# Two layers: rotary attention with experts, linear attention with LoRA gates

A Trainium2 kernel in raw Bass, and a series of changes to it. Each change is traced through the code, then its result is given.

The kernel runs four blocks of 512 rows, and SP, Pool, PE, ACT and DVE each have an instruction stream of their own, ordered only by semaphores. The first layer's attention is a loop over 128 halves (`HALVES`): PE makes scores, ACT's `exps` writes `probs`, PE sums the values into `ps[6]`, and ACT's `outputs` copies each of the 16 groups to `OU`. Side work is placed by the list `slots`: rotated queries and keys are split into three BF16 parts and stored by SP through `parts_dram`, and each group's maxima are split in the same way and loaded by `load_max` into rows of `QS`. A second loop runs the experts with further side work from `beside`, and `layer2` finishes the linear attention and the gated LoRA layer. Counts such as `split_done`, `parts_st`, `maxp_done`, `maxrow_ld`, `exp_done` and `pv_done` tell each engine when a buffer is ready or free.

## The inputs

The reference program's inputs, by name, type and shape:

~~~text
L0_attn_x: float32 [4, 512, 128]
L0_attn_W_qkv: float32 [128, 384]
L0_attn_b_qkv: float32 [384]
L0_attn_W_out: float32 [128, 128]
L0_attn_b_out: float32 [128]
L0_ffn_w_gate: float32 [16, 128]
L0_ffn_w1_e: float32 [16, 64, 128]
L0_ffn_w3_e: float32 [16, 64, 128]
L0_ffn_w2_e: float32 [16, 128, 64]
L0_ffn_w1_s: float32 [128, 128]
L0_ffn_w3_s: float32 [128, 128]
L0_ffn_w2_s: float32 [128, 128]
L1_attn_Wq: float32 [128, 128]
L1_attn_bq: float32 [128]
L1_attn_Wk: float32 [128, 128]
L1_attn_bk: float32 [128]
L1_attn_Wv: float32 [128, 128]
L1_attn_bv: float32 [128]
L1_attn_Wo: float32 [128, 128]
L1_attn_bo: float32 [128]
L1_attn_random_matrix: float32 [8, 32]
L1_ffn_W: float32 [128, 128]
L1_ffn_b: float32 [128]
L1_ffn_R: float32 [8, 128]
L1_ffn_A: float32 [8, 16, 128]
L1_ffn_B: float32 [8, 128, 16]
~~~

## The kernel

This version passes the check below. Parts that the changes do not touch are left out, as marked.

~~~python
from contextlib import ExitStack
import numpy as np
import concourse.bass as bass
from concourse import mybir
P = 128
F32 = mybir.dt.float32
BF16 = mybir.dt.bfloat16
ALU = mybir.AluOpType
ACT = mybir.ActivationFunctionType
X = mybir.AxisListType.X
NB, T, D = 4, 512, 128
NT = T // P
H, DH = 16, 8
HG = 4
NG = H // HG
GROUPS = NB * NG
KROW = 96
AHEAD = 2 * HG * NT + 4
E0, F0, EP = 16, 64, 8
E1, R1 = 8, 16
M1 = 32
KVW = HG * DH + HG
LN_EPS = 1e-5
TWO_ONES = float(np.array([0x3F803F80], np.uint32).view(np.float32)[0])
EARLY = dict(w_kq=4 * D, b_rope=4, cos=T, sin=T, w_v=D, ident=P, bv_row=D)
LATE = dict(w_out=D, bout_row=D, wg=E0, w1=E0 * F0, w3=E0 * F0, w2=EP * D, w1s=D, w3s=D, w2s=D, reset16=NT * E0,
            wqT=D, wkT=D, wv1=D, wo1=D, rbd=H * M1, bq_col=1, bk_rep=P, bv1_row=D, bo1_row=D, mask=KVW,
            lr=E1, la=E1 * R1, lw=D, lb=D, lb_row=D, reset8=NT * E1)
def columns(widths):
    at, out = 0, {}
    for name, n in widths.items():
        out[name] = (at, at + n)
        at += n
    return out, at
EARLY_AT, EARLY_N = columns(EARLY)
LATE_AT, LATE_N = columns(LATE)
def program(nc, x_in, xT_in, early_in, late_in, sel_in, identb_in, parts_dram, out):
    with ExitStack() as ctx:
        def sb(name, shape, dt=F32):
            return ctx.enter_context(nc.sbuf_tensor(name, shape, dt))
        def sem(name):
            return ctx.enter_context(nc.semaphore(name))
# ... lines 43 to 54 left out
        QS = [sb(f"QS{i}", [P, H, T], BF16) for i in range(2)]
        KS = [sb(f"KS{i}", [P, H, T], BF16) for i in range(2)]
        VA = [sb(f"VA{i}", [P, NT, H, 32]) for i in range(2)]
        probs = sb("probs", [P, 2, HG, T])
        OU = sb("OU", [P, 2, NG, T])
# ... lines 60 to 80 left out
        KVB = sb("KVB", [P, NG, KVW])
# ... lines 82 to 91 left out
        QF = A1.rearrange("p (i c t) -> p i c t", i=2, c=NT)
        KF = B1[:, 0:4 * T].rearrange("p (n f) -> p n f", n=NT)
# ... lines 94 to 96 left out
        psum = ctx.enter_context(nc.psum_tensor("psum", [P, 8, 512], F32))
# ... lines 98 to 123 left out
        MISC = 7
        HALVES = GROUPS * NT * 2
        PAIRS = EP + 1
        last = NB - 1
        prologue = [("rope", b, m) for b in range(2) for m in range(4)] + [("val", 0, 0), ("max", 0, 0)]
        slots = [[] for _ in range(HALVES)]
        for b in range(NB):
            w = 32 * b
            for g in range(4):
                if 4 * b + g + 1 < GROUPS:
                    slots[max(0, w + 8 * g - 2)].append(("max", 4 * b + g + 1, 0))
            if b + 1 < NB:
                slots[max(1, w - 1)].append(("stacks", b + 1, 0))
                slots[w + 13].append(("val", b + 1, 0))
            if b + 2 < NB:
                for m, at in enumerate((8, 10, 16, 18)):
                    slots[w + at].append(("rope", b + 2, m))
            if b:
                for i, at in enumerate((1, 3, 5, 9)):
                    slots[w + at].append(("heads", b - 1, i))
                for kind, at in (("attnT", 12), ("proj", 15), ("norm", 24), ("resT", 26)):
                    slots[w + at].append((kind, b - 1, 0))
        for at, kind, b in ((1, "gate", 0), (16, "combine", 0), (17, "gate", 1), (31, "combine", 1)):
            slots[32 * last + at].append((kind, b, 0))
        beside = [[] for _ in range(NB * PAIRS)]
        for at, kind, b, i in ((1, "heads", 3, 0), (1, "heads", 3, 1), (2, "heads", 3, 2), (2, "heads", 3, 3),
                               (3, "attnT", 3, 0), (7, "proj", 3, 0), (8, "norm", 3, 0),
                               (9, "resT", 3, 0), (9, "chunk", 0, 0), (11, "norm1", 0, 0), (12, "x2T", 0, 0), (12, "gate", 2, 0),
                               (13, "wR", 0, 0), (14, "wR", 0, 1), (15, "qb", 0, 0), (17, "combine", 2, 0), (17, "kb", 0, 0),
                               (18, "chunk", 1, 0), (20, "norm1", 1, 0), (21, "x2T", 1, 0), (21, "gate", 3, 0),
                               (26, "combine", 3, 0), (27, "chunk", 2, 0), (29, "norm1", 2, 0), (30, "x2T", 2, 0)):
            beside[at].append((kind, b, i))
        def front(b):
            return ([("K", b, c) for c in range(4)] + [("V", b, 0)] + [("Q", b, c) for c in range(4)]
                    + [("KV", b, 0), ("O", b, 0), ("O", b, 1)])
        def back(b):
            return [(k, b, 0) for k in ("AT", "Y1", "norm2", "x3T", "lg", "ghT", "Y2", "norm3")]
        f0 = front(0)
        layer2 = ([("chunk", last, 0)] + f0[:3] + [("norm1", last, 0)] + f0[3:5] + [("x2T", last, 0)] + f0[5:])
        for b in range(1, NB):
            f, k = front(b), back(b - 1)
# ... lines 165 to 200 left out
        def bank_of(u):
            return ps[turn[u][0]]
        def wait_free(eng, u):
            bank, n = turn[u]
            if n:
                eng.wait_ge(*read_out(uses[bank][n - 1]))
        def wait_full(eng, u):
            bank, n = turn[u]
            eng.wait_ge(ps_full[bank], n + 1 - sum(v[0] == "y_e" for v in uses[bank][:n]))
        def fullness(u):
            return ps_full[turn[u][0]]
        def wide(stack, first, end):
            return stack[first:end, :, :].rearrange("p h t -> p (h t)").bitcast(F32)
        block = ctx.enter_context(nc.Block())
        @block.sync
        def _(sp):
# ... lines 217 to 221 left out
            def store_parts(b):
                for i in range(2):
                    sp.wait_ge(split_done[i], 3 * (b + 1))
                    sp.dma_start(parts_dram[b, i].rearrange("p r t -> r p t"), parts[:, i, :, :]).then_inc(parts_st[i], 16)
            def load_stacks(b, h0, h1, done):
                for i in range(2):
# ... lines 228 to 239 left out
            def load_max(G):
                sp.wait_ge(maxp_done, G + 1)
                if G >= 2:
                    sp.wait_ge(maxrow_ld[G % 2], 48 * (G // 2))
                g = G % NG
                for i in range(3):
                    dst = QS[(G // NG) % 2][KROW + i:KROW + i + 1, HG * g:HG * (g + 1), :]
                    sp.dma_start(dst.rearrange("i h (q t) -> i (h q) t", q=NT), maxp[:, G % 2, i, :])\
                        .then_inc(maxrow_ld[G % 2], 16)
            store_parts(0)
            sp.wait_ge(init_dve, 2)
            sp.wait_ge(init_pool, 1)
            load_stacks(0, 0, HG, qk_first)
            load_stacks(0, HG, H, qk_ld[0])
            sp.dma_start(xT[:, 2 * T:], xT_in[:, 2 * T:]).then_inc(x_ld, 16)
            load_max(0)
            store_parts(1)
            sp.dma_start(res[:, :, :], x_in.rearrange("(n p) d -> p n d", p=P)).then_inc(res_ld, 16)
            for w in range(HALVES):
                for kind, a, m in slots[w]:
                    if kind == "max":
                        load_max(a)
                    if kind == "rope" and m == 3:
                        store_parts(a)
                    if kind == "stacks":
                        if a >= 2:
                            sp.wait_ge(s_full, 32 * (a - 1))
                        else:
                            sp.wait_ge(init_pool, 2)
                        load_stacks(a, 0, H, qk_ld[a % 2])
                if w == 7:
                    sp.dma_start(late[:, :], late_in).then_inc(late_ld, 16)
                    sp.dma_start(sel[:, :, :], sel_in).then_inc(late_ld, 16)
                    sp.dma_start(identb[:, :], identb_in).then_inc(late_ld, 16)
            sp.wait_ge(kb_done, 1)
# ... lines 275 to 280 left out
            sp.wait_ge(stored, 16 * NB)
        @block.gpsimd
        def _(pool):
            n = [0]
            def link(ins):
                n[0] += 1
                ins.then_inc(pool_chain, 1)
                pool.wait_ge(pool_chain, n[0])
            def tt(o, a, b, op):
                return nc.gpsimd.tensor_tensor(out=o, in0=a, in1=b, op=op)
            def rope_split(b, i):
                v = rot[:, 2 * i, :]
                pool.wait_ge(rot_done, 4 * (b - 1) + 2 * i + 2)
                pool.wait_ge(parts_st[i], 16 * b)
                link(tt(v, v, c_["cos"], ALU.mult))
                link(tt(rot[:, 2 * i + 1, :], rot[:, 2 * i + 1, :], c_["sin"], ALU.mult))
                link(tt(v, v, rot[:, 2 * i + 1, :], ALU.add))
                for p in range(3):
                    if p < 2:
                        nc.gpsimd.tensor_scalar(parts[:, i, p, :], v, 1.0, None, ALU.mult).then_inc(split_done[i], 1)
                        pool.wait_ge(split_done[i], 3 * b + p + 1)
                    if p == 0:
                        link(tt(v, v, parts[:, i, 0, :], ALU.subtract))
                    if p == 1:
                        tt(parts[:, i, 2, :], v, parts[:, i, 1, :], ALU.subtract).then_inc(split_done[i], 1)
            def max_split(G):
                pool.wait_ge(maxT_done, G + 1)
                if G >= 2:
                    pool.wait_ge(maxrow_ld[G % 2], 48 * (G // 2))
                v = maxT[:, G % 2, :]
                o = maxp[:, G % 2, :, :]
                link(nc.gpsimd.tensor_scalar(o[:, 0, :], v, 1.0, None, ALU.mult))
                link(tt(v, v, o[:, 0, :], ALU.subtract))
                link(nc.gpsimd.tensor_scalar(o[:, 1, :], v, 1.0, None, ALU.mult))
                tt(o[:, 2, :], v, o[:, 1, :], ALU.subtract).then_inc(maxp_done, 1)
            def deviation(k, b):
                pool.wait_ge(stat_done[k], b + 1)
                link(nc.gpsimd.tensor_scalar(var[:, b, :], mv[:, b, :, 1], LN_EPS, None, ALU.add))
                tt(rstd[:, b, :], var[:, b, :], minus_half[:, :], ALU.pow).then_inc(rstd_done[k], 1)
            def add_row(name, b):
                v = res[:, b * NT:(b + 1) * NT, :]
                tt(v, v, c_[name].unsqueeze(1).to_broadcast([P, NT, D]), ALU.add).then_inc(bias_done, 1)
            def beside_pool(kind, a, m):
                if kind == "rope" and m % 2 == 1 and a:
                    rope_split(a, m // 2)
                if kind == "max":
                    max_split(a)
                if kind == "norm":
                    deviation(0, a)
                if kind == "norm1":
                    deviation(1, a)
                if kind == "norm2":
                    deviation(2, a)
                if kind == "norm3":
                    deviation(3, a)
                if kind == "x2T":
                    pool.wait_ge(resT_done, NB + a + 1)
                    add_row("bo1_row", a)
                if kind == "x3T":
                    pool.wait_ge(resT_done, 2 * NB + a + 1)
                    add_row("lb_row", a)
                if kind == "Q":
                    i = 4 * a + m
                    pool.wait_ge(expq_done, i + 1)
                    if i >= 2:
                        pool.wait_ge(qf_done, i - 1)
                    nc.gpsimd.tensor_scalar(mq_[:, i % 2, :], eq_[:, i % 2, :], 1.0, None, ALU.min).then_inc(minq_done, 1)
            link(nc.gpsimd.memset(minus_half[:, :], -0.5))
            nc.gpsimd.memset(wide(KS[0], 64, KROW), 0.0).then_inc(init_pool, 1)
            pool.wait_ge(init_pool, 1)
            link(nc.gpsimd.memset(wide(QS[1], 64, KROW), 0.0))
            link(nc.gpsimd.memset(wide(KS[1], 64, KROW), 0.0))
            nc.gpsimd.memset(wide(KS[1], KROW, P), TWO_ONES).then_inc(init_pool, 1)
            pool.wait_ge(init_pool, 2)
            pool.wait_ge(table_ld, 16)
            beside_pool("rope", 1, 1)
            for i in range(2):
                link(nc.gpsimd.memset(VA[i][:, :, :, DH + 1:], 0.0))
                nc.gpsimd.memset(VA[i][:, :, :, DH:DH + 1], 1.0).then_inc(init_pool, 1)
                pool.wait_ge(init_pool, i + 3)
            beside_pool("max", 0, 0)
            beside_pool("rope", 1, 3)
            link(nc.gpsimd.memset(onesb[:, :], 1.0))
            nc.gpsimd.memset(V36[:, :, :, :], 1.0).then_inc(init_pool, 1)
            pool.wait_ge(init_pool, 5)
            for w in range(HALVES):
                for s in slots[w]:
                    beside_pool(*s)
                if w == 7:
                    pool.wait_ge(res_ld, 16)
                    pool.wait_ge(late_ld, 48)
                if w % 32 == 7:
                    add_row("bout_row", w // 32)
            for one in beside + [layer2]:
                for s in one:
                    beside_pool(*s)
        @block.tensor
        def _(pe):
            mm = nc.tensor.matmul
            tr = nc.tensor.transpose
            def scores_for_max(u):
                G, i = divmod(u, HG * NT)
                b, h, qt = G // NG, HG * (G % NG) + i // NT, i % NT
                if i == 0 and G == 0:
                    pe.wait_ge(qk_first, 64)
                if i == 0 and (G == 1 or G and G % NG == 0):
                    pe.wait_ge(qk_ld[b % 2], 64 * (b // 2 + 1))
                if u >= 2:
                    pe.wait_ge(sm_free, u - 1)
                mm(ps[4 + u % 2][:, :], QS[b % 2][0:KROW, h, qt * P:(qt + 1) * P], KS[b % 2][0:KROW, h, :],
                   start=True, stop=True).then_inc(sm_full, 1)
            def scores(w):
# ... lines 393 to 397 left out
                if kt == 0 and hf == 0:
                    pe.wait_ge(maxrow_ld[G % 2], 48 * (G // 2 + 1))
                if w >= 2:
                    pe.wait_ge(exp_done, w - 1)
# ... lines 402 to 406 left out
            def values(n, half):
# ... lines 408 to 410 left out
                if half == 0:
                    pe.wait_ge(exp_done, 2 * n + 2)
                    if n % (NG * NT) == 0:
                        pe.wait_ge(v_done, b + 1)
                        pe.wait_ge(init_pool, 4)
                    if kt == 0 and G:
                        pe.wait_ge(o_evac, G)
                for j in range(HG):
                    h = HG * (G % NG) + j
                    last_ = mm(ps[6][32 * j:32 * j + 32, q], VA[b % 2][:, kt, h, :], probs[:, n % 2, j, q],
                               start=(kt == 0 and half == 0), stop=(kt == NT - 1), tile_position=(0, 32 * j),
                               skip_group_check=True)
                if half:
                    last_.then_inc(pv_done, 1)
            def beside_pe(kind, b, m):
                if kind in ("norm", "norm1", "norm2", "norm3", "chunk", "stacks"):
                    return
                u = (kind, b, m)
                o = bank_of(u)
                def tile_of(t):
                    return xT[:, b * T + t * P:b * T + (t + 1) * P]
                def cols(t, n_=P):
                    return o[:, t * n_:(t + 1) * n_]
                if kind == "heads" and m == 0:
                    pe.wait_ge(o_evac, NG * (b + 1))
                if kind == "attnT":
                    pe.wait_ge(attn_done, NT * (b + 1))
                if kind == "AT":
# ... lines 439 to 449 left out
                if kind == "combine":
                    pe.wait_ge(cparts_done, b + 1)
                if kind == "K" and m == 0:
                    pe.wait_ge(resT_done, NB + b + 1)
                    pe.wait_ge(wr_done, 2)
# ... lines 455 to 553 left out
                def ahead(i):
                    u = AHEAD + 4 * n + i
                    if u < GROUPS * HG * NT:
                        scores_for_max(u)
# ... lines 558 to 571 left out
            def down(i):
# ... lines 573 to 583 left out
                last_.then_inc(down_done, 1)
            pe.wait_ge(exp_done, HALVES)
            pe.wait_ge(sm_free, GROUPS * HG * NT)
            for i in range(NB * PAIRS):
# ... lines 588 to 607 left out
        def _(act):
            fn = nc.scalar.activation
            def exps(w):
                n, hf = divmod(w, 2)
                act.wait_ge(s_full, w + 1)
                if n >= 2:
                    act.wait_ge(pv_done, n - 1)
                fn(probs[:, n % 2, 2 * hf:2 * hf + 2, :], psum[:, 2 * hf:2 * hf + 2, :], ACT.Exp,
                   scale=float(DH) ** -0.5).then_inc(exp_done, 1)
            def outputs(G):
                b = G // NG
                act.wait_ge(pv_done, NT * (G + 1))
                if b >= 2 and G % NG == 0:
                    wait_full(act, ("heads", b - 2, 3))
                fn(OU[:, b % 2, G % NG, :], ps[6][:, :], ACT.Copy).then_inc(o_evac, 1)
            def beside_act(kind, a, m):
                u = (kind, a, m)
                if kind == "rope" and a:
                    wait_full(act, u)
                    act.wait_ge(split_done[m // 2], 3 * a)
                    fn(rot[:, m, :], bank_of(u)[:, :], ACT.Identity, bias=c_["b_rope"][:, m:m + 1]).then_inc(rot_done, 1)
                if kind == "max":
                    wait_full(act, u)
                    if a >= 2:
                        act.wait_ge(maxp_done, a - 1)
                    fn(maxT[:, a % 2, :], bank_of(u)[0:HG * NT, 0:P], ACT.Copy).then_inc(maxT_done, 1)
                if kind in ("attnT", "AT"):
                    wait_full(act, u)
                    if kind == "AT" and a:
                        wait_full(act, ("Y1", a - 1, 0))
                    if kind == "AT" and not a:
                        wait_full(act, ("proj", last, 0))
                    if kind == "attnT" and a:
                        wait_full(act, ("proj", a - 1, 0))
                    fn(attnT[:, :], bank_of(u)[:, :], ACT.Copy).then_inc(attnT_done, 1)
                if kind in ("resT", "x2T", "x3T"):
                    wait_full(act, u)
                    if kind == "x2T":
                        act.wait_ge(down_done, (a + 1) * PAIRS)
                    fn(xT[:, a * T:(a + 1) * T], bank_of(u)[:, :], ACT.Copy).then_inc(resT_done, 1)
                if kind == "gate":
                    wait_full(act, u)
                    if a:
                        act.wait_ge(cparts_done, a)
                    fn(rt[:, 0, :], bank_of(u)[:, 0:NT * E0], ACT.Exp, scale=-1.0).then_inc(expneg_done, 1)
                if kind == "combine":
                    wait_full(act, u)
                    fn(cT[:, a, :], bank_of(u)[0:3 * E0, :], ACT.Copy).then_inc(cT_done, 1)
                if kind == "wR":
                    wait_full(act, u)
                    fn((wqR, wkR)[m][:, :], bank_of(u)[:, :], ACT.Copy).then_inc(wr_done, 1)
                if kind == "K":
                    i = 4 * a + m
                    wait_full(act, u)
                    if i >= 2:
                        act.wait_ge(kf_done, i - 1)
                    fn(ek_[:, i % 2, :], bank_of(u)[:, :], ACT.Exp, bias=minus1[:, 0:1]).then_inc(expk_done, 1)
                if kind == "Q":
                    i = 4 * a + m
                    wait_full(act, u)
                    if i == 0:
                        act.wait_ge(row_done, 1)
                    if i >= 2:
                        act.wait_ge(minq_done, i - 1)
                    fn(eq_[:, i % 2, :], bank_of(u)[:, :], ACT.Exp, bias=qb[:, m:m + 1]).then_inc(expq_done, 1)
                if kind == "lg":
                    act.wait_ge(lsub_done, a + 1)
                    fn(rt[:, 1, 0:NT * E1], rt[:, 0, 0:NT * E1], ACT.Exp).then_inc(lexp_done, 1)
                if kind == "ghT":
                    wait_full(act, u)
                    if a:
                        wait_full(act, ("Y2", a - 1, 0))
                    fn(ghT[:, :], bank_of(u)[:, :], ACT.Copy).then_inc(ghT_done, 1)
            act.wait_ge(init_dve, 1)
            fn(rt[:, 23, 0:1], minus1[:, 0:1], ACT.Exp)
            for s in prologue:
                beside_act(*s)
            exps(0)
            for n in range(HALVES // 2):
                exps(2 * n + 1)
                for s in slots[2 * n]:
                    beside_act(*s)
                if n % NT == NT - 1:
                    outputs(n // NT)
                if 2 * n + 2 < HALVES:
                    exps(2 * n + 2)
                for s in slots[2 * n + 1]:
                    beside_act(*s)
            for i in range(NB * PAIRS):
                u = ("gate_e", i, 0)
                wait_full(act, u)
                if i >= 2:
                    act.wait_ge(hid_done, i - 1)
                fn(gate_s[:, i % 2, :], bank_of(u)[:, :], ACT.Silu).then_inc(silu_done, 1)
                for s in beside[i]:
                    beside_act(*s)
            for s in layer2:
                beside_act(*s)
        @block.vector
        def _(dve):
            V = nc.vector
            n = [0]
            def link(ins):
                n[0] += 1
                ins.then_inc(dve_chain, 1)
                dve.wait_ge(dve_chain, n[0])
            def after(ins):
                n[0] += 1
                at = n[0]
                ins.then_inc(dve_chain, 1)
                yield
                dve.wait_ge(dve_chain, at)
            running = []
            def step(count):
                for _ in range(count):
                    while running and next(running[0], "end") == "end":
                        running.pop(0)
                        if not running:
                            return
            def finish():
                while running:
                    step(1)
            def tt(o, a, b, op):
                return V.tensor_tensor(out=o, in0=a, in1=b, op=op)
            def r3(k, e):
                return rt[:, k, 0:NT * e].rearrange("p (t e) -> p t e", e=e)
# ... lines 734 to 746 left out
            def statistics(k, b):
                dve.wait_ge(sum_done[k], b + 1)
                for t in range(NT):
                    ins = V.bn_stats(stats[:, t, :], z[:, b % 2, t, :])
                    if t < NT - 1:
                        yield
                yield from after(ins)
                for t in range(NT):
                    ins = V.bn_aggr(mv[:, b, t, :], stats[:, t, :])
                ins.then_inc(stat_done[k], 1)
                yield
            def normalise(k, b):
                dve.wait_ge(rstd_done[k], b + 1)
                target = outb if k == 3 else res
                for t in range(NT):
                    ins = V.tensor_scalar(target[:, b * NT + t, :], z[:, b % 2, t, :], mv[:, b, t, 0:1],
                                          rstd[:, b, t:t + 1], ALU.subtract, ALU.mult)
                    if t == NT - 1:
                        ins.then_inc(res_done[k], 1)
                    yield
            def top(vals, m8, k, e, at, reset):
                thr = m8[:, :, k - 1:k].to_broadcast([P, NT, e])
                gt, eq, inc, le = (r3(at + i, e) for i in range(4))
                cnt = rt[:, at + 4, 0:NT]
                tt(eq, vals, thr, ALU.is_equal)
                yield from after(tt(gt, vals, thr, ALU.is_gt))
                V.tensor_tensor_scan(rt[:, at + 2, 0:NT * e], c_[reset], rt[:, at + 1, 0:NT * e], 0.0, ALU.mult, ALU.add)
                yield from after(V.reduce_sum(cnt, gt, X))
                yield from after(V.tensor_scalar(cnt, cnt, -1.0, float(k), ALU.mult, ALU.add))
                yield from after(tt(le, inc, cnt.unsqueeze(2).to_broadcast([P, NT, e]), ALU.is_le))
                yield from after(tt(eq, eq, le, ALU.mult))
                yield from after(tt(gt, gt, eq, ALU.add))
            def route(a):
# ... lines 780 to 820 left out
                yield from after(V.tensor_copy(cparts[:, :, E0:2 * E0], w))
                tt(cparts[:, :, 2 * E0:], w, cparts[:, :, E0:2 * E0], ALU.subtract).then_inc(cparts_done, 1)
                yield
            def lora_gates(b):
# ... lines 825 to 834 left out
                yield from top(gate8[:, :, :], m8, 2, E1, 6, "reset8")
                yield from after(tt(gate8[:, :, :], gate8[:, :, :], r3(6, E1), ALU.mult))
                yield from after(V.reduce_sum(tot, gate8[:, :, :], X))
                yield from after(V.tensor_scalar(tot, tot, 1e-6, None, ALU.add))
                yield from after(V.reciprocal(tot, tot))
                yield from after(tt(gate8[:, :, :], gate8[:, :, :], tot.unsqueeze(2).to_broadcast([P, NT, E1]), ALU.mult))
                u = ("lh", b, 0)
                wait_full(dve, u)
                if b:
                    wait_full(dve, ("ghT", b - 1, 0))
                for t in range(NT):
                    ins = tt(gh[:, t, :].rearrange("p (e r) -> p e r", r=R1),
                             bank_of(u)[:, t * P:(t + 1) * P].rearrange("p (e r) -> p e r", r=R1),
                             gate8[:, t, :].unsqueeze(2).to_broadcast([P, E1, R1]), ALU.mult)
                    if t < NT - 1:
                        yield
                ins.then_inc(gh_done, 1)
                yield
            def reduce_scores(u):
                G, i = divmod(u, HG * NT)
                dve.wait_ge(sm_full, u + 1)
                if i == 0 and G >= 4:
                    wait_full(dve, ("max", G - 4, 0))
                V.tensor_reduce(out=negmax[:, G % 4, i:i + 1], in_=ps[4 + u % 2][:, :], axis=X, op=ALU.max,
                                negate=True).then_inc(sm_free, 1)
            def beside_dve(kind, a, m):
                u = (kind, a, m)
                if kind == "rope" and a == 0:
                    wait_full(dve, u)
                    if m == 0:
                        dve.wait_ge(table_ld, 16)
                    V.scalar_tensor_tensor(out=rot[:, m, :], in0=bank_of(u)[:, :], scalar=c_["b_rope"][:, m:m + 1],
                                           in1=c_["cos"] if m % 2 == 0 else c_["sin"],
                                           op0=ALU.add, op1=ALU.mult).then_inc(rot0_done, 1)
                    if m % 2:
                        dve.wait_ge(rot0_done, m + 1)
                        i = m // 2
                        v = rot[:, m - 1, :]
                        link(tt(v, v, rot[:, m, :], ALU.add))
                        V.tensor_copy(parts[:, i, 0, :], v).then_inc(split_done[i], 1)
                        dve.wait_ge(split_done[i], 1)
                        link(tt(v, v, parts[:, i, 0, :], ALU.subtract))
                        V.tensor_copy(parts[:, i, 1, :], v).then_inc(split_done[i], 1)
                        dve.wait_ge(split_done[i], 2)
                        tt(parts[:, i, 2, :], v, parts[:, i, 1, :], ALU.subtract).then_inc(split_done[i], 1)
                if kind == "val":
                    wait_full(dve, u)
# ... lines 882 to 886 left out
                if kind == "heads":
# ... lines 888 to 892 left out
                    tt(attn[:, a % 2, m, :].rearrange("p (h d) -> p h d", d=DH), v[:, :, 0:DH],
                       rden[:, m, :].unsqueeze(2).to_broadcast([P, H, DH]), ALU.mult).then_inc(attn_done, 1)
                if kind in ("proj", "Y1", "Y2"):
                    wait_full(dve, u)
# ... lines 897 to 909 left out
                if kind == "qb":
                    wait_full(dve, u)
                    V.tensor_copy(qb[:, :], bank_of(u)[:, 0:4])
                    V.tensor_scalar(qb1[:, :], bank_of(u)[:, 0:4], 1.0, None, ALU.add).then_inc(row_done, 1)
                if kind == "kb":
                    wait_full(dve, u)
                    V.tensor_scalar(kbias[:, :], bank_of(u)[:, :], 1.0, None, ALU.add).then_inc(row_done, 1)
                    dve.wait_ge(row_done, 2)
                    link(V.tensor_copy(kparts[0:1, 0, :], kbias[0:1, :]))
                    link(tt(kbias[0:1, :], kbias[0:1, :], kparts[0:1, 0, :], ALU.subtract))
                    link(V.tensor_copy(kparts[0:1, 1, :], kbias[0:1, :]))
                    tt(kparts[0:1, 2, :], kbias[0:1, :], kparts[0:1, 1, :], ALU.subtract).then_inc(kb_done, 1)
                if kind == "K":
                    i = 4 * a + m
# ... lines 924 to 926 left out
                    V.scalar_tensor_tensor(out=KF[:, m, :], in0=ek_[:, i % 2, :], scalar=1.0, in1=bank_of(u)[:, :],
                                           op0=ALU.min, op1=ALU.max).then_inc(kf_done, 1)
                    step(3)
                if kind == "V":
# ... lines 931 to 939 left out
                if kind == "Q":
# ... lines 941 to 944 left out
                    V.scalar_tensor_tensor(out=QF[:, a % 2, m, :], in0=bank_of(u)[:, :], scalar=qb1[:, m:m + 1],
                                           in1=mq_[:, i % 2, :], op0=ALU.add, op1=ALU.max).then_inc(qf_done, 1)
                    step(3)
                if kind == "KV":
# ... lines 949 to 951 left out
                    tt(KVB[:, :, :], bank_of(u)[:, 0:4 * KVW].rearrange("p (c k) -> p c k", k=KVW),
                       c_["mask"].unsqueeze(1).to_broadcast([P, NG, KVW]), ALU.mult).then_inc(kvb_done, 1)
                    step(8)
                if kind == "O":
# ... lines 956 to 959 left out
                    nrm = rt[:, 20, 0:32].rearrange("p (tc h) -> p tc h", h=HG)
                    link(V.tensor_scalar(nrm, v[:, :, HG * DH:], 256e-6, None, ALU.max))
                    link(V.reciprocal(rt[:, 21, 0:32], rt[:, 20, 0:32]))
                    for t in range(2):
                        ins = tt(attn[:, a % 2, 2 * m + t, :].rearrange("p (c h d) -> p c h d", h=HG, d=DH),
                                 v[:, 4 * t:4 * t + 4, 0:32].rearrange("p c (h d) -> p c h d", d=DH),
                                 rt[:, 21, 16 * t:16 * t + 16].rearrange("p (c h) -> p c h", h=HG).unsqueeze(3)
                                 .to_broadcast([P, NG, HG, DH]), ALU.mult)
                    ins.then_inc(attn_done, 1)
                    step(8)
                if kind == "lg":
                    wait_full(dve, u)
                    lg = bank_of(u)[:, 0:NT * E1].rearrange("p (t e) -> p t e", e=E1)
                    mx = rt[:, 2, 0:NT]
                    link(V.tensor_reduce(out=mx, in_=lg, axis=X, op=ALU.max))
                    tt(r3(0, E1), lg, mx.unsqueeze(2).to_broadcast([P, NT, E1]), ALU.subtract).then_inc(lsub_done, 1)
                    running.append(lora_gates(a))
            V.memset(minus1[:, :], -1.0).then_inc(init_dve, 1)
            V.memset(wide(QS[0], 64, KROW), 0.0).then_inc(init_dve, 1)
            for s in prologue[:4]:
                beside_dve(*s)
            dve.wait_ge(early_ld, 16)
            beside_dve(*prologue[8])
            V.memset(wide(KS[0], KROW, P), TWO_ONES).then_inc(init_dve, 1)
            for u in range(AHEAD):
                reduce_scores(u)
            for w in range(HALVES):
                for i in range(2):
                    if AHEAD + 2 * w + i < GROUPS * HG * NT:
                        reduce_scores(AHEAD + 2 * w + i)
                    step(2)
                for s in slots[w]:
                    beside_dve(*s)
            finish()
            for i in range(NB * PAIRS):
                b, p = divmod(i, PAIRS)
                u = ("up_e", i, 0)
                dve.wait_ge(silu_done, i + 1)
                wait_full(dve, u)
                if i >= 3:
                    dve.wait_ge(down_done, i - 2)
                if p == EP:
                    tt(hid[:, i % 3, :], gate_s[:, i % 2, :], bank_of(u)[:, :], ALU.mult).then_inc(hid_done, 1)
                else:
                    tt(prod[:, i % 2, :], gate_s[:, i % 2, :], bank_of(u)[:, :], ALU.mult).then_inc(prod_done, 1)
                    step(2)
                    dve.wait_ge(prod_done, b * EP + p + 1)
                    c = ("comb_e", i, 0)
                    wait_full(dve, c)
                    tt(hid[:, i % 3, :], prod[:, i % 2, :], bank_of(c)[:, :], ALU.mult).then_inc(hid_done, 1)
                step(4)
                for s in beside[i]:
                    beside_dve(*s)
            finish()
            for s in layer2:
                beside_dve(*s)
            finish()
def rows(v):
    return np.broadcast_to(np.asarray(v)[None, :], (P, v.shape[0]))
def kernel(**inputs):
# ... lines 1020 to 1046 left out
    def reset(e):
        v = np.ones((P, NT, e), np.float32)
        v[:, :, 0] = 0.0
        return v.reshape(P, NT * e)
# ... lines 1051 to 1070 left out
    args = [nc.dram_tensor(k, v.shape, mybir.dt.from_np(v.dtype), kind="ExternalInput").ap() for k, v in arrays.items()]
    parts_dram = nc.dram_tensor("parts_dram", (NB, 2, 3, D, T), BF16, kind="Internal").ap()
    out = nc.dram_tensor("out_y", (NB * T, D), F32, kind="ExternalOutput").ap()
# ... lines 1074 to 1077 left out
~~~

## The check

Each version is built for the chip and then run in the instruction-level simulator with its race detector on. The run must end, and the outputs must be finite and agree with the reference within bounds. A version can fail by a data race (a PSUM bank conflict among them), a semaphore race, a deadlock, NaN or inf, wrong values, a read of memory that it has not written, or a refusal by the build. The simulator fills memory that was never written with NaN and refuses most reads of bytes that still belong to an earlier tile.

## Change 1, to the kernel above

~~~diff
--- before.py
+++ after.py
@@ -136,8 +136,10 @@
                 slots[max(1, w - 1)].append(("stacks", b + 1, 0))
                 slots[w + 13].append(("val", b + 1, 0))
             if b + 2 < NB:
-                for m, at in enumerate((8, 10, 16, 18)):
+                for m, at in enumerate((7, 8, 16, 17)):
                     slots[w + at].append(("rope", b + 2, m))
+                slots[w + 15].append(("split", b + 2, 0))
+                slots[w + 23].append(("split", b + 2, 1))
             if b:
                 for i, at in enumerate((1, 3, 5, 9)):
                     slots[w + at].append(("heads", b - 1, i))
@@ -259,7 +261,7 @@
                 for kind, a, m in slots[w]:
                     if kind == "max":
                         load_max(a)
-                    if kind == "rope" and m == 3:
+                    if kind == "split" and m == 1:
                         store_parts(a)
                     if kind == "stacks":
                         if a >= 2:
@@ -295,14 +297,14 @@
                 link(tt(v, v, c_["cos"], ALU.mult))
                 link(tt(rot[:, 2 * i + 1, :], rot[:, 2 * i + 1, :], c_["sin"], ALU.mult))
                 link(tt(v, v, rot[:, 2 * i + 1, :], ALU.add))
-                for p in range(3):
-                    if p < 2:
-                        nc.gpsimd.tensor_scalar(parts[:, i, p, :], v, 1.0, None, ALU.mult).then_inc(split_done[i], 1)
-                        pool.wait_ge(split_done[i], 3 * b + p + 1)
-                    if p == 0:
-                        link(tt(v, v, parts[:, i, 0, :], ALU.subtract))
-                    if p == 1:
-                        tt(parts[:, i, 2, :], v, parts[:, i, 1, :], ALU.subtract).then_inc(split_done[i], 1)
+                nc.gpsimd.tensor_scalar(parts[:, i, 0, :], v, 1.0, None, ALU.mult).then_inc(split_done[i], 1)
+            def rest_split(b, i):
+                v = rot[:, 2 * i, :]
+                pool.wait_ge(split_done[i], 3 * b + 1)
+                link(tt(v, v, parts[:, i, 0, :], ALU.subtract))
+                nc.gpsimd.tensor_scalar(parts[:, i, 1, :], v, 1.0, None, ALU.mult).then_inc(split_done[i], 1)
+                pool.wait_ge(split_done[i], 3 * b + 2)
+                tt(parts[:, i, 2, :], v, parts[:, i, 1, :], ALU.subtract).then_inc(split_done[i], 1)
             def max_split(G):
                 pool.wait_ge(maxT_done, G + 1)
                 if G >= 2:
@@ -323,6 +325,8 @@
             def beside_pool(kind, a, m):
                 if kind == "rope" and m % 2 == 1 and a:
                     rope_split(a, m // 2)
+                if kind == "split":
+                    rest_split(a, m)
                 if kind == "max":
                     max_split(a)
                 if kind == "norm":
@@ -354,12 +358,14 @@
             pool.wait_ge(init_pool, 2)
             pool.wait_ge(table_ld, 16)
             beside_pool("rope", 1, 1)
+            beside_pool("split", 1, 0)
             for i in range(2):
                 link(nc.gpsimd.memset(VA[i][:, :, :, DH + 1:], 0.0))
                 nc.gpsimd.memset(VA[i][:, :, :, DH:DH + 1], 1.0).then_inc(init_pool, 1)
                 pool.wait_ge(init_pool, i + 3)
             beside_pool("max", 0, 0)
             beside_pool("rope", 1, 3)
+            beside_pool("split", 1, 1)
             link(nc.gpsimd.memset(onesb[:, :], 1.0))
             nc.gpsimd.memset(V36[:, :, :, :], 1.0).then_inc(init_pool, 1)
             pool.wait_ge(init_pool, 5)
@@ -423,7 +429,7 @@
                 if half:
                     last_.then_inc(pv_done, 1)
             def beside_pe(kind, b, m):
-                if kind in ("norm", "norm1", "norm2", "norm3", "chunk", "stacks"):
+                if kind in ("norm", "norm1", "norm2", "norm3", "chunk", "stacks", "split"):
                     return
                 u = (kind, b, m)
                 o = bank_of(u)
~~~

This change moves the rope slots, ends `rope_split` after its first part, puts the other two parts in `rest_split` under a new "split" slot kind, and keys `store_parts` to that kind. Two things are to be checked: whether every `rope_split` has a matching `rest_split` that brings `split_done` to `3 * (b + 1)` before `store_parts` needs it, and whether `rot` stays unwritten between the two halves.

DVE splits block 0 and leaves each `split_done[i]` at 3. For block 1 Pool calls "rope" and then "split" for both halves before its loop. For block 2 the odd ropes stand in `slots` at 8 and 17 and the splits at 15 and 23; for block 3 they are at 40 and 49, 47 and 55. `rope_split` adds one and `rest_split` two, which gives 6, 9 and 12, the `3 * (b + 1)` that `store_parts` awaits. SP stores at entries 23 and 55, where Pool issues the last part, and on both queues the "max" of 22 or 54 comes first.

`rest_split` still reads `rot[:, 2 * i, :]`. ACT's rope branch writes there after waiting for `split_done[m // 2]` at `3 * a`, which for block 3 is 9, the completion of block 2's third part. DVE's rope branch is limited to `a == 0`. The subtract waits for `3 * b + 1`, so the first part has finished with `v`, and `parts` is not rewritten until `parts_st[i]` reaches `16 * b`.

Verdict: it passes the check.

Result: the version passed the check.

## Change 2, on top of change 1

This one passes the check and is taken as given; later changes start from it.

~~~diff
--- before.py
+++ after.py
@@ -688,15 +688,17 @@
             fn(rt[:, 23, 0:1], minus1[:, 0:1], ACT.Exp)
             for s in prologue:
                 beside_act(*s)
-            exps(0)
+            for w in range(3):
+                exps(w)
             for n in range(HALVES // 2):
-                exps(2 * n + 1)
+                if 2 * n + 3 < HALVES:
+                    exps(2 * n + 3)
+                if n % NT == NT - 1:
+                    outputs(n // NT)
                 for s in slots[2 * n]:
                     beside_act(*s)
-                if n % NT == NT - 1:
-                    outputs(n // NT)
-                if 2 * n + 2 < HALVES:
-                    exps(2 * n + 2)
+                if 2 * n + 4 < HALVES:
+                    exps(2 * n + 4)
                 for s in slots[2 * n + 1]:
                     beside_act(*s)
             for i in range(NB * PAIRS):
~~~

## Change 3, on top of change 2

~~~diff
--- before.py
+++ after.py
@@ -261,7 +261,7 @@
                 for kind, a, m in slots[w]:
                     if kind == "max":
                         load_max(a)
-                    if kind == "split" and m == 1:
+                    if kind == "rope" and m == 3:
                         store_parts(a)
                     if kind == "stacks":
                         if a >= 2:
~~~

This change makes SP call `store_parts` at the "rope" entry with `m == 3`, while `rest_split` stays at the later "split" entries. Two things are to be checked: whether Pool can reach `rest_split` while SP is held on `split_done`, with no `maxrow_ld` count needed from a `load_max` queued behind it, and whether `store_parts` still waits for all three parts of both halves before reading `parts`.

`("rope", 2, 3)` is in `slots[17]` and `("split", 2, 1)` in `slots[23]`; for block 3 they are in 49 and 55. Between them SP acts only on `("max", 4, 0)` in 22, or `("max", 8, 0)` in 54, so `load_max(4)` and `load_max(8)` are the loads that now queue behind `store_parts`.

Pool runs `max_split(4)` just before `rest_split(2, 1)`. It waits for `maxrow_ld[0]` at 96, supplied by `load_max(0)` and `load_max(2)`, both ahead of the store. `max_split(8)` needs 192, complete with `load_max(6)` of entry 38. ACT reaches "max" 4 after `exps(25)`, a group 3 half, whose `maxrow_ld[1]` of 96 ends with `load_max(3)` of entry 14. The 48 that `load_max(4)` adds is awaited by group 4's scores, which follow the "max" 4 transpose, and by Pool and SP at entry 38.

`store_parts` still executes `sp.wait_ge(split_done[i], 3 * (b + 1))` before each half's DMA. For block 2 that is 9: one from `rope_split`, two from `rest_split`, on top of 6. Pool's next write of `parts` waits for `parts_st[i]` at 48.

Verdict: it passes the check.

Result: the version passed the check.

## Change 4, on top of change 2

~~~diff
--- before.py
+++ after.py
@@ -365,7 +365,6 @@
                 pool.wait_ge(init_pool, i + 3)
             beside_pool("max", 0, 0)
             beside_pool("rope", 1, 3)
-            beside_pool("split", 1, 1)
             link(nc.gpsimd.memset(onesb[:, :], 1.0))
             nc.gpsimd.memset(V36[:, :, :, :], 1.0).then_inc(init_pool, 1)
             pool.wait_ge(init_pool, 5)
~~~

This change removes the Pool call `beside_pool("split", 1, 1)` that follows `beside_pool("rope", 1, 3)` before the main loop. Two things are to be checked: whether `split_done[1]` still reaches the 6 that `store_parts(1)` awaits, and whether the later waits on `split_done[1]`, in `rest_split` and in ACT's "rope" branch, still match the increments made for each block.

DVE's block 0 leaves `split_done[1]` at 3 and `rope_split(1, 1)` adds one, which makes 4. The deleted call was the only `rest_split(1, 1)`, because `slots` holds splits for blocks 2 and 3 alone. SP, after `load_max(0)`, stands in `store_parts(1)` waiting for 6.

The next increment of `split_done[1]` would come from `rope_split(2, 1)` in `slots[17]`, which needs `parts_st[1]` at 32, the very store that SP has not issued. ACT's rope branch for block 2, `m` 2, also asks for 6, and `rest_split(2, 1)` would ask for 7. Those mismatches lie further on; Pool and ACT stop before them.

`load_max(1)` of `slots[0]` is queued behind SP's wait, so `maxrow_ld[1]` stays at 0. `scores(8)`, the first of group 1, needs 48, so `s_full` stays at 8. ACT's `exps(8)` needs 9 and stands before `slots[6]`, so `("max", 2, 0)` is not evacuated and `maxT_done` stays at 2. Pool's `max_split(2)` needs 3. SP waits for Pool, Pool for ACT, ACT for PE, and PE for SP.

Verdict: it deadlocks.

Result: the version deadlocked.

~~~text
DeadlockException: Deadlock detected!
simulate(): machine quiescent with 17 timeline(s) still parked — deadlock:
  core 0 I-270: parked on SemWait { wait: SyncWait { sync_type: semaphore, id: 125, ant_name: Some("maxT_done"), wait_mode: sem_ge_imm, wait_value: Some(3), wait_reg: None }, receive_overhead_ns: 8 }
  core 0 I-3328: parked on SemWait { wait: SyncWait { sync_type: semaphore, id: 110, ant_name: Some("s_full"), wait_mode: sem_ge_imm, wait_value: Some(9), wait_reg: None }, receive_overhead_ns: 4 }
  core 0 I-4211: parked on SemWait { wait: SyncWait { sync_type: semaphore, id: 108, ant_name: Some("sm_full"), wait_mode: sem_ge_imm, wait_value: Some(48), wait_reg: None }, receive_overhead_ns: 7 }
[cut]
~~~
